# A change to a kernel

A Trainium2 kernel in raw Bass. Each change is traced through the code before it is run; then its result is given, and at the end why.

## The inputs

The reference program's inputs, by name, type and shape:

~~~text
x: float32 [64, 32, 512]
cond_128: float32 [64, 128]
fside_S_0: float32 [32]
L0_cond_W0: float32 [128, 128]
L0_cond_b0: float32 [128]
L0_cond_W1: float32 [128, 128]
L0_cond_b1: float32 [128]
L0_cond_W2: float32 [128, 8]
L0_cond_b2: float32 [8]
L0_cond_weight: float32 [8, 32, 32, 1]
L0_cond_bias_k: float32 [8, 32]
L0_attn_Wq: float32 [512, 512]
L0_attn_Wkv: float32 [512, 32]
L0_attn_Wo: float32 [512, 512]
L0_cond2_weight: float32 [32, 8, 9]
L0_cond2_c_weight: float32 [32, 128]
L0_ffn_W_org: float32 [512, 512]
L0_ffn_lora_down: float32 [8, 512, 64]
L0_ffn_lora_up: float32 [8, 64, 512]
L0_ffn_lora_keys: float32 [8, 128]
L0_ffn_Wq: float32 [128, 512]
~~~

## The kernel

This version passes the check below. Parts that the changes do not touch are left out, as marked.

~~~python
import concourse.bass as bass
from concourse import mybir
from contextlib import ExitStack
F32 = mybir.dt.float32
F32R = mybir.dt.float32r
ALU = mybir.AluOpType
ACT = mybir.ActivationFunctionType
AX = mybir.AxisListType
P = 128
BATCH, SEQ, DIM = 64, 32, 512
TOK = BATCH * SEQ
GROUPS = 8
GT = TOK // GROUPS
GB = GT // SEQ
NQ = GT // P
PH = DIM // P
HEADS, HD = 32, 16
HC = P // HD
PAIRS = GB // 2
EXPERTS, RANK = 8, 64
MIX = 8
HI, LO = 0, 1
# ... lines 23 to 32 left out
KEEP_AT, KEEP_N = columns(KEEP)
WEIGHTS = ["wq", "wo", "wd", "worg", "wu"]
def build(nc, x_d, start_d, keep_d, kvc_d, w_d, swap_d, out_d):
    ctx = ExitStack()
    with ctx:
        def sb(name, shape, dt=F32):
            return ctx.enter_context(nc.sbuf_tensor(name, shape, dt))
        def sem(name):
            return ctx.enter_context(nc.semaphore(name))
        W = {n: sb(n, [P, 2, PH, DIM], F32R) for n in WEIGHTS}
        wkv = sb("wkv", [P, 2, PH, 4, 2 * HD], F32R)
        wconv = sb("wconv", [P, 2, 3, P], F32R)
        keep = sb("keep", [P, KEEP_N])
        c1_y = sb("c1_y", [P, 2, PH, GT], F32R)
        o_h = sb("o_h", [P, 2, PH, GT], F32R)
        q_x = sb("q_x", [P, 2, PH * GT], F32R)
        kdiag = sb("kdiag", [P, 2, HC, GT], F32R)
# ... lines 50 to 55 stand in the diff
        soft = sb("soft", [P, 5, DIM])
        aggb = sb("aggb", [P, TOK])
        ctxb = sb("ctxb", [P, BATCH])
        mixd = sb("mixd", [P, 2, NQ, 4, SEQ], F32R)
        mix_att = sb("mix_att", [P, BATCH // 4, MIX])
        mix_a = sb("mix_a", [P, NQ, SEQ])
        mix_hl = sb("mix_hl", [P, 2, NQ, SEQ], F32R)
        smx = sb("smx", [P, PAIRS, 2 * HC])
        ssum = sb("ssum", [P, PAIRS, 2 * HC])
        srec = sb("srec", [P, PAIRS, 2 * HC])
        ysum = sb("ysum", [P, PH, GB])
        co = sb("co", [P, 4, GB * EXPERTS])
        comx = sb("comx", [P, 3, GB])
        coef = sb("coef", [P, 2, EXPERTS // 2, GB])
        attd = sb("attd", [P, BATCH // 4])
        mixs = sb("mixs", [P, 24])
        keep_bank = sb("keep_bank", [P, SEQ * MIX])
        hmlp = aggb[:, 0:2 * BATCH].rearrange("p (a b) -> p a b", a=2)
        diag_att = aggb[:, DIM:DIM + BATCH // 4 * MIX]
        start = soft[:, 3:5, :].rearrange("p a b -> p (a b)")
        def st(name):
            a, b = START_AT[name]
            return start[:, a:b]
# ... lines 79 to 81 left out
        def q_half(s, k):
            return q_x[:, s, :].rearrange("p (b c s) -> p b c s", b=GB, c=PH)[:, :, 2 * k:2 * k + 2, :]
# ... lines 84 to 87 left out
        def yt_view(q):
            return ytbank[q].rearrange("p (b t o) -> p b t o", b=4, t=PH)
        def y_part(s, q):
            return c1_y[:, s, :, q * P:(q + 1) * P].rearrange("p t (o b) -> p b t o", b=4)
        ones = kp("ones")
        kvt = tmp[:, 0, 0:GT]
        kv_hl = soft[:, 3, :].bitcast(F32R).rearrange("p (s n) -> p s n", s=2)
        vnat = tmp[:, 1, :]
        kv_in = tmp[:, 0, 0:128].rearrange("p (t n) -> p t n", t=PH)
        def pb(name, banks=1):
            return ctx.enter_context(nc.psum_tensor(name, [P, banks, DIM], F32))
        feat, score, aux = pb("feat", 2), pb("score", 2), pb("aux", 2)
        rows = [pb(f"rows{q}") for q in range(NQ)]
        feat, sc = [feat[:, k, :] for k in range(2)], [score[:, k, :] for k in range(2)]
        row = [r[:, 0, :] for r in rows]
        small = aux[:, 1, :]
        ybank = [aux[:, 0, :], feat[0]]
# ... lines 105 to 111 stand in the diff
        out_done = [sem(f"out_done{q}") for q in range(NQ)]
        zeroed = sem("zeroed")
        w_hi, w_lo, kvc_hi, kvc_lo = sem("w_hi"), sem("w_lo"), sem("kvc_hi"), sem("kvc_lo")
        mlp_mm, mlp_act, mixs_dve, mixs_exp, bank_kept = (sem("mlp_mm"), sem("mlp_act"), sem("mixs_dve"),
                                                          sem("mixs_exp"), sem("bank_kept"))
        ctx_mm, ctx_done = sem("ctx_mm"), sem("ctx_done")
        agg_outer, agg_mm, agg_done = sem("agg_outer"), sem("agg_mm"), sem("agg_done")
        mix_prod, mix_red, mix_split, mix_ready = (sem("mix_prod"), sem("mix_red"), sem("mix_split"),
                                                   sem("mix_ready"))
        x_hi, x_lo = sem("x_hi"), sem("x_lo")
        c1_mm, c1_t, c1_hi, c1_lo = sem("c1_mm"), sem("c1_t"), sem("c1_hi"), sem("c1_lo")
        kv_mm, kv_t, kv_hi, kv_lo, v_tr, v_ready = (sem("kv_mm"), sem("kv_t"), sem("kv_hi"), sem("kv_lo"),
                                                    sem("v_tr"), sem("v_ready"))
        q_mm, q_hi, q_lo = sem("q_mm"), sem("q_hi"), sem("q_lo")
        s_mm, s_bias, s_max, s_sub, s_exp, s_sum, s_rec, s_norm, s_tr, p_hi, p_lo = (
            sem("s_mm"), sem("s_bias"), sem("s_max"), sem("s_sub"), sem("s_exp"), sem("s_sum"),
            sem("s_rec"), sem("s_norm"), sem("s_tr"), sem("p_hi"), sem("p_lo"))
        av_mm, o_hi, o_lo = sem("av_mm"), sem("o_hi"), sem("o_lo")
        wo_mm, x1_add = sem("wo_mm"), sem("x1_add")
        xph_hi, xph_lo = sem("xph_hi"), sem("xph_lo")
        y_mm, y_t, yt_mm, y_sum, y_hi, y_lo = sem("y_mm"), sem("y_t"), sem("yt_mm"), sem("y_sum"), sem("y_hi"), sem("y_lo")
        co_mm, co_dve, co_exp = sem("co_mm"), sem("co_dve"), sem("co_exp")
        h_mm, h_t, h_hi, h_lo = sem("h_mm"), sem("h_t"), sem("h_hi"), sem("h_lo")
        out_mm, out_add = sem("out_mm"), sem("out_add")
        swap_out = [sem(f"swap_out{q}") for q in range(NQ)]
        swap_rows = [swap_d[q].rearrange("t i m j -> (i m) t j") for q in range(NQ)]
        swap_cols = [swap_d[q].rearrange("t i m j -> (t i) (m j)") for q in range(NQ)]
# ... lines 139 to 174 stand in the diff
            def load_x(g):
                sp.dma_start(xin[:].rearrange("p (q c) -> p q c", q=NQ),
# ... lines 177 to 189 stand in the diff
                    sp.dma_start(out_g[:, bass.ds(b, 1), q].squeeze(1), x1[:, q, :]).then_inc(out_done[q], 16)
                for q in range(NQ):
# ... lines 192 to 217 stand in the diff
        @block.tensor
        def _(pe):
            def split_mm(out, a_hi, a_lo, b_hi, b_lo, first, last):
                pe.matmul(out, a_hi, b_hi, start=first, stop=False)
                pe.matmul(out, a_hi, b_lo, start=False, stop=False)
                return pe.matmul(out, a_lo, b_hi, start=False, stop=last)
            pe.wait_ge(zeroed, 3)
            pe.wait_ge(start_in, 16)
            pe.matmul(small[:, 0:BATCH], st("w0"), st("condT"), start=True, stop=True).then_inc(mlp_mm, 1)
            pe.matmul(sc[0][:, 0:BATCH], st("cwT"), st("condT"), start=True, stop=True).then_inc(ctx_mm, 1)
            pe.wait_ge(mlp_act, 1)
            pe.matmul(small[:, 0:BATCH], st("w1"), hmlp[:, 0, :], start=True, stop=True).then_inc(mlp_mm, 1)
            pe.wait_ge(mlp_act, 2)
            pe.matmul(small[0:BATCH, 0:MIX], hmlp[:, 1, :], st("w2"), start=True, stop=True).then_inc(mlp_mm, 1)
            pe.wait_ge(mixs_dve, 7)
            pe.matmul(small[:, 0:NB4 * MIX], st("sel")[0:BATCH, :], diag_att[0:BATCH, :],
                      start=True, stop=True).then_inc(mlp_mm, 1)
            def agg_part(c):
                pe.wait_ge(agg_outer, c + 1)
                if c == 0:
                    pe.wait_ge(keep_in, 16)
                    pe.wait_ge(ctx_done, 1)
                if c >= 2:
                    pe.wait_ge(agg_done, c - 1)
                pe.matmul(sc[c % 2], ones, soft[:, c % 2, :], start=True, stop=True).then_inc(agg_mm, 1)
            def mix(g):
                pe.wait_ge(x_hi, g + 1)
                pe.wait_ge(x_lo, NQ * (g + 1))
                pe.wait_ge(mix_ready, g + 1)
                for k in range(2):
                    for t in range(2 * k, 2 * k + 2):
                        for q in range(NQ):
# ... lines 250 to 252 left out
                            mm = split_mm(feat[k][:, at:at + P], xs[HI], xs[LO], ms[HI], ms[LO], True, True)
                    mm.then_inc(c1_mm, 1)
            def kv_and_q(g):
                pe.wait_ge(kvc_hi, 1)
                pe.wait_ge(kvc_lo, 1)
                for t in range(PH):
# ... lines 259 to 262 left out
                    mm = split_mm(small[:, 0:GT], ws[HI], ws[LO], c1_y[:, HI, t, :], c1_y[:, LO, t, :],
                                  t == 0, t == PH - 1)
                mm.then_inc(kv_mm, 1)
                pe.wait_ge(w_hi, PH)
                pe.wait_ge(w_lo, PH)
                for c in range(PH):
                    for t in range(PH):
                        ws = [W["wq"][:, s, t, c * P:(c + 1) * P] for s in (HI, LO)]
                        at = (c % 2) * GT
                        mm = split_mm(feat[c // 2][:, at:at + GT], ws[HI], ws[LO],
                                      c1_y[:, HI, t, :], c1_y[:, LO, t, :], t == 0, t == PH - 1)
                    if c % 2:
                        mm.then_inc(q_mm, 1)
            def scores(g, p):
# ... lines 277 to 282 left out
                for b in (2 * p, 2 * p + 1):
# ... lines 284 to 286 left out
                    mm = split_mm(sc[p % 2][:, at:at + GT], qs[HI], qs[LO], ks[HI], ks[LO], True, True)
                mm.then_inc(s_mm, 1)
            def attend(b):
                pe.wait_ge(v_ready, b + 1)
                for q in range(NQ):
                    pe.wait_ge(p_hi, PAIRS * b + 2 * q + 2)
                    pe.wait_ge(p_lo, PAIRS * b + 2 * q + 2)
                    for m in range(4):
# ... lines 295 to 297 left out
                        mm = split_mm(avbank[q][:, m // 2, m % 2 * GT:(m % 2 + 1) * GT],
                                      vs[HI], vs[LO], ps[HI], ps[LO], True, True)
                    mm.then_inc(av_mm, 1)
            def out_proj(b):
                pe.wait_ge(w_hi, 2 * PH)
                pe.wait_ge(w_lo, 2 * PH)
                for q in range(NQ):
                    pe.wait_ge(o_hi, 2 * (NQ * b + q + 1))
                    pe.wait_ge(o_lo, 2 * (NQ * b + q + 1))
                    for c in range(PH):
                        os = [o_h[:, s, c, q * P:(q + 1) * P] for s in (HI, LO)]
                        mm = split_mm(row[q], os[HI], os[LO], W["wo"][:, HI, c, :], W["wo"][:, LO, c, :],
                                      c == 0, c == PH - 1)
                    mm.then_inc(wo_mm, 1)
            def conv(b, with_front):
                for q in range(NQ):
                    pe.wait_ge(xph_hi, NQ * b + q + 1)
                    pe.wait_ge(xph_lo, NQ * b + q + 1)
                    if q == 1 and with_front:
                        pe.wait_ge(q_hi, 2 * (b + 1) + 1)
                        pe.wait_ge(q_lo, 2 * (b + 1) + 1)
                    for k in range(3):
                        xs = [xphase[:, s, 4 * q:4 * q + 4, k:k + P] for s in (HI, LO)]
                        mm = split_mm(ybank[q], wconv[:, HI, k, :], wconv[:, LO, k, :], xs[HI], xs[LO],
                                      k == 0, k == 2)
                    mm.then_inc(y_mm, 1)
            def transpose_y(b, with_front):
                for q in range(NQ):
# ... lines 326 to 328 left out
                    for m in range(4):
                        mm = pe.transpose(ytbank[q][:, m * P:(m + 1) * P], tmp[:, q, m * P:(m + 1) * P], kp("ident"))
                    mm.then_inc(yt_mm, 1)
            def coef_query(b):
                pe.wait_ge(y_sum, NQ * (b + 1))
                for t in range(PH):
                    mm = pe.matmul(small[:, 0:GB], kp("wq2")[:, t * P:(t + 1) * P], ysum[:, t, :],
                                   start=(t == 0), stop=(t == PH - 1))
                mm.then_inc(co_mm, 1)
            def coef_scores(b):
                pe.wait_ge(co_dve, CO * b + 2)
                pe.matmul(small[:, 64:64 + GB * EXPERTS], ones, co[:, 1, :], start=True, stop=True)\
                  .then_inc(co_mm, 1)
            def lora_down(b, k):
                pe.wait_ge(w_hi, 3 * PH)
                pe.wait_ge(w_lo, 3 * PH)
                pe.wait_ge(y_hi, NQ * (b + 1))
                pe.wait_ge(y_lo, NQ * (b + 1))
                for e in (2 * k, 2 * k + 1):
                    for t in range(PH):
                        ws = [W["wd"][:, s, t, e * P:(e + 1) * P] for s in (HI, LO)]
                        at = (e % 2) * GT
# ... lines 351 to 360 stand in the diff
                             t == 0, False)
# ... lines 362 to 378 stand in the diff
                if p == 0:
                    pe.wait_ge(agg_done, 4)
                scores(0, p)
            with pe.Fori(1, GROUPS) as g:
                attend(g - 1)
                mix(g)
                out_proj(g - 1)
                kv_and_q(g)
                conv(g - 1, True)
                scores(g, 0)
# ... lines 389 to 424 stand in the diff
                copy(q_x[:, HI, :], xin[:]).then_inc(x_hi, 1)
            def aggb_copy(c):
                act.wait_ge(agg_mm, c + 1)
                copy(aggb[:, c * DIM:(c + 1) * DIM], sc[c % 2]).then_inc(agg_done, 1)
            def c1_split(g):
                for k in range(2):
# ... lines 431 to 442 stand in the diff
            def probs_split(g, p):
                act.wait_ge(s_tr, PAIRS * g + p + 1)
                copy(probsT[:, HI, 2 * p:2 * p + 2].rearrange("p a b c -> p (a b c)"),
                     soft[:, 3 + p % 2, :]).then_inc(p_hi, 1)
            def o_split(b):
                for q in range(NQ):
# ... lines 449 to 463 stand in the diff
                               scale=1.0 / (SEQ * 128.0 ** 0.5)).then_inc(co_exp, 1)
            def h_split(b):
                for k in range(2):
# ... lines 467 to 540 stand in the diff
                return pool.tensor_tensor(out, whole, hi.bitcast(F32), ALU.subtract)
            pool.memset(kdiag[:].bitcast(F32).rearrange("p a b c -> p (a b c)"), 0.0).then_inc(zeroed, 1)
            pool.memset(vdiag[:].bitcast(F32).rearrange("p s b z c d -> p (s b z c d)"), 0.0).then_inc(zeroed, 1)
            pool.memset(xphase[:, :, :, 0:P + 2:P + 1].bitcast(F32), 0.0).then_inc(zeroed, 1)
            def split_weight(n):
                pool.wait_ge(w_hi, n + 1)
                pool.wait_ge(w_lo, n)
                w = W[WEIGHTS[n // PH]]
                lo_of(w[:, LO, n % PH, :], stage(n), w[:, HI, n % PH, :]).then_inc(w_lo, 1)
            def x_split(g):
                pool.wait_ge(x_hi, g + 1)
                for q in range(NQ):
                    sl = slice(q * DIM, (q + 1) * DIM)
                    lo_of(q_x[:, LO, sl], xin[:, sl], q_x[:, HI, sl]).then_inc(x_lo, 1)
            def mix_product(g):
                for q in range(NQ):
                    last = pool.tensor_tensor(
# ... lines 558 to 561 left out
            def mix_diag(g):
                pool.wait_ge(mix_split, 2 * (g + 1))
                pool.tensor_tensor(
                    mixd[:].rearrange("p s q m o -> p (s q) m o"),
                    mix_hl[:].bitcast(F32).rearrange("p s q o -> p (s q) o").unsqueeze(2)
                    .to_broadcast((P, 2 * NQ, 4, SEQ)),
                    kp("lane").unsqueeze(1).unsqueeze(3).to_broadcast((P, 2 * NQ, 4, SEQ)),
                    ALU.mult).then_inc(mix_ready, 1)
            def c1_split(g):
                for k in range(2):
                    pool.wait_ge(c1_hi, 2 * g + k + 1)
                    sl = [c1_y[:, s, 2 * k:2 * k + 2, :].rearrange("p a b -> p (a b)") for s in (HI, LO)]
                    lo_of(sl[LO], tmp[:, k, :], sl[HI]).then_inc(c1_lo, 1)
            def v_spread(g):
                pool.wait_ge(zeroed, 3)
# ... lines 577 to 583 left out
            def heads(ap):
                return ap.rearrange("p (h k) -> p h k", k=SEQ)
            def s_subtract(g, p):
                pool.wait_ge(s_max, PAIRS * g + p + 1)
# ... lines 588 to 590 left out
            def s_normalize(g, p):
                pool.wait_ge(s_rec, PAIRS * g + p + 1)
                s = heads(soft[:, p % 3, :])
                pool.tensor_tensor(s, s, srec[:, p, :].unsqueeze(2).to_broadcast((P, 2 * HC, SEQ)),
                                   ALU.mult).then_inc(s_norm, 1)
            def xph_split(b):
                for q in range(NQ):
                    pool.wait_ge(xph_hi, NQ * b + q + 1)
                    lo_of(xphase[:, LO, 4 * q:4 * q + 4, 1:P + 1],
                          xin[:, q * DIM:(q + 1) * DIM].rearrange("p (b j) -> p b j", b=4),
                          xphase[:, HI, 4 * q:4 * q + 4, 1:P + 1]).then_inc(xph_lo, 1)
            def h_split(b):
                for k in range(2):
                    pool.wait_ge(h_hi, 2 * b + k + 1)
                    sl = [o_h[:, s, 2 * k:2 * k + 2, :].rearrange("p a b -> p (a b)") for s in (HI, LO)]
                    lo_of(sl[LO], tmp[:, k, :], sl[HI]).then_inc(h_lo, 1)
            pool.wait_ge(kvc_hi, 1)
            lo_of(wkv[:, LO], kv_in.unsqueeze(2).to_broadcast((P, PH, 4, 2 * HD)), wkv[:, HI])
# ... lines 609 to 630 stand in the diff
            s_normalize(0, 0)
            s_subtract(0, 2)
            s_normalize(0, 1)
# ... lines 634 to 649 stand in the diff
                s_subtract(g, 2)
                s_normalize(g, 1)
                s_subtract(g, 3)
                s_normalize(g, 2)
                h_split(g - 1)
                s_normalize(g, 3)
                if not last:
                    pool.wait_ge(s_tr, PAIRS * g + 2)
                    mix_product(g + 1).then_inc(mix_prod, 1)
                    x_split(g + 1)
                    mix_diag(g + 1)
            with pool.Fori(1, GROUPS - 1) as g:
                body(g, False)
            body(GROUPS - 1, True)
            b = GROUPS - 1
            xph_split(b)
            h_split(b)
        @block.vector
        def _(dve):
            add, sub, mult = ALU.add, ALU.subtract, ALU.mult
            def heads(ap):
                return ap.rearrange("p (h k) -> p h k", k=SEQ)
            def split_weight(n):
                dve.wait_ge(w_hi, n + 1)
                w = W[WEIGHTS[n // PH]]
                dve.tensor_tensor(w[:, LO, n % PH, :], stage(n), w[:, HI, n % PH, :].bitcast(F32), sub)\
                   .then_inc(w_lo, 1)
            dve.wait_ge(start_in, 16)
            dve.tensor_copy(keep_bank[:], st("bank_w")).then_inc(bank_kept, 1)
            dve.wait_ge(ctx_mm, 1)
            dve.tensor_scalar(ctxb[:], sc[0][:, 0:BATCH], st("fside"), None, add).then_inc(ctx_done, 1)
# ... lines 681 to 683 left out
            dve.wait_ge(mlp_mm, 3)
            dve.tensor_tensor(lg[:, 0:MIX], small[0:B, 0:MIX], st("b2")[0:B, :], add).then_inc(mixs_dve, 1)
            dve.wait_ge(mixs_dve, 1)
            dve.tensor_reduce(lg[:, 16:17], lg[:, 0:MIX], AX.X, ALU.max).then_inc(mixs_dve, 1)
            dve.wait_ge(mixs_dve, 2)
            dve.tensor_scalar(lg[:, 0:MIX], lg[:, 0:MIX], lg[:, 16:17], None, sub).then_inc(mixs_dve, 1)
            dve.wait_ge(mixs_exp, 1)
            dve.tensor_reduce(lg[:, 17:18], lg[:, 8:8 + MIX], AX.X, add).then_inc(mixs_dve, 1)
            dve.wait_ge(mixs_dve, 4)
            dve.reciprocal(lg[:, 18:19], lg[:, 17:18]).then_inc(mixs_dve, 1)
            dve.wait_ge(mixs_dve, 5)
            dve.tensor_scalar(lg[:, 0:MIX], lg[:, 8:8 + MIX], lg[:, 18:19], None, mult).then_inc(mixs_dve, 1)
            dve.wait_ge(mixs_dve, 6)
            dve.tensor_tensor(diag_att[0:B, :].rearrange("p (q k) -> p q k", k=MIX),
                              lg[:, 0:MIX].unsqueeze(1).to_broadcast((B, NB4, MIX)),
                              st("qmask")[0:B, :].unsqueeze(2).to_broadcast((B, NB4, MIX)), mult)\
               .then_inc(mixs_dve, 1)
            dve.wait_ge(mlp_mm, 4)
            dve.tensor_copy(mix_att[:], small[:, 0:NB4 * MIX].rearrange("p (q k) -> p q k", k=MIX))\
               .then_inc(mixs_dve, 1)
            dve.wait_ge(mixs_dve, 8)
# ... lines 705 to 716 left out
            for q in range(NQ):
                last = dve.tensor_tensor(
# ... lines 719 to 739 left out
            def kv(g):
                dve.wait_ge(kv_mm, g + 1)
                dve.tensor_scalar(kvt, small[:, 0:GT], kp("kvscale"), None, mult).then_inc(kv_t, 1)
                dve.wait_ge(kv_hi, g + 1)
                dve.tensor_tensor(kv_hl[:, LO, :], kvt, kv_hl[:, HI, :].bitcast(F32), sub).then_inc(kv_lo, 1)
                dve.wait_ge(kv_lo, g + 1)
                dve.transpose(vnat, kv_hl.bitcast(F32).rearrange("p s n -> p (s n)")).then_inc(v_tr, 1)
            def q_rest(g):
                for k in range(2):
                    dve.wait_ge(q_hi, 2 * g + k + 1)
                    dve.tensor_tensor(q_half(LO, k), feat[k].rearrange("p (c b s) -> p b c s", c=2, b=GB),
                                      q_half(HI, k).bitcast(F32), sub).then_inc(q_lo, 1)
            def s_biased(g, p, first):
                n = PAIRS * g + p
                dve.wait_ge(s_mm, n + 1)
                if p == 3:
                    dve.wait_ge(s_tr, n - 2)
                elif not first:
                    dve.wait_ge(s_tr, PAIRS * g)
# ... lines 759 to 762 left out
                dve.tensor_reduce(smx[:, p, :], heads(s), AX.X, ALU.max).then_inc(s_max, 1)
            def s_total(g, p):
                n = PAIRS * g + p
                dve.wait_ge(s_exp, n + 1)
                dve.tensor_reduce(ssum[:, p, :], heads(soft[:, p % 3, :]), AX.X, add).then_inc(s_sum, 1)
                dve.wait_ge(s_sum, n + 1)
                dve.reciprocal(srec[:, p, :], ssum[:, p, :]).then_inc(s_rec, 1)
            def s_transpose(g, p, first):
# ... lines 771 to 774 left out
                dve.transpose(soft[:, 3 + p % 2, :], soft[:, p % 3, :]).then_inc(s_tr, 1)
            def probs_rest(g, p):
                dve.wait_ge(p_hi, PAIRS * g + p + 1)
                sl = [probsT[:, s, 2 * p:2 * p + 2].rearrange("p a b c -> p (a b c)") for s in (HI, LO)]
                dve.tensor_tensor(sl[LO], soft[:, 3 + p % 2, :], sl[HI].bitcast(F32), sub).then_inc(p_lo, 1)
            def o_rest(b):
                for q in range(NQ):
                    dve.wait_ge(o_hi, 2 * (NQ * b + q + 1))
                    for half in range(2):
                        dve.tensor_tensor(o_part(LO, half, q), av_part(half, q),
                                          o_part(HI, half, q).bitcast(F32), sub).then_inc(o_lo, 1)
            def attn_residual(b):
                for q in range(NQ):
                    dve.wait_ge(x1_in[q], 16 * (b + 1))
                    dve.wait_ge(wo_mm, NQ * b + q + 1)
                    dve.tensor_tensor(x1[:, q, :], row[q], x1[:, q, :], add).then_inc(x1_add, 1)
            def y_context(b, with_front):
                for q in range(NQ):
                    dve.wait_ge(y_mm, NQ * b + q + 1)
                    if with_front:
                        dve.wait_ge(c1_lo, 2 * (b + 2))
                        dve.wait_ge(v_ready, b + 2)
                    dve.tensor_tensor(
# ... lines 798 to 808 stand in the diff
            def coef_1(b):
                dve.wait_ge(co_mm, 2 * b + 1)
                dve.tensor_copy(co[:, 0, 0:GB], small[:, 0:GB]).then_inc(co_dve, 1)
                dve.wait_ge(co_dve, CO * b + 1)
                dve.tensor_tensor(co[:, 1, :].rearrange("p (b e) -> p b e", e=EXPERTS),
                                  co[:, 0, 0:GB].unsqueeze(2).to_broadcast((P, GB, EXPERTS)),
                                  kp("keysT").unsqueeze(1).to_broadcast((P, GB, EXPERTS)), mult)\
                   .then_inc(co_dve, 1)
            def coef_2(b):
                lg = small[:, 64:64 + GB * EXPERTS].rearrange("p (b e) -> p b e", e=EXPERTS)
                ex = co[:, 3, :].rearrange("p (b e) -> p b e", e=EXPERTS)
                dve.wait_ge(co_mm, 2 * b + 2)
                dve.tensor_reduce(comx[:, 0, :], lg, AX.X, ALU.max).then_inc(co_dve, 1)
                dve.wait_ge(co_dve, CO * b + 3)
                dve.tensor_tensor(co[:, 2, :].rearrange("p (b e) -> p b e", e=EXPERTS), lg,
                                  comx[:, 0, :].unsqueeze(2).to_broadcast((P, GB, EXPERTS)), sub)\
                   .then_inc(co_dve, 1)
                return ex
# ... lines 827 to 841 left out
            def hidden(b):
                for k in range(2):
                    dve.wait_ge(h_mm, 2 * b + k + 1)
                    dve.wait_ge(co_dve, CO * (b + 1))
                    dve.wait_ge(yt_mm, NQ * b + k + 1)
                    dve.tensor_tensor(
                        tmp[:, k, :].rearrange("p (e s b) -> p e s b", s=SEQ, b=4),
                        feat[k].rearrange("p (e s b) -> p e s b", s=SEQ, b=4),
                        coef[:, 1, 2 * k:2 * k + 2, :].rearrange("p e (q b) -> p (e q) b", b=4).unsqueeze(2)
                        .to_broadcast((P, 2 * NQ, SEQ, 4)), mult)\
                       .then_inc(h_t, 1)
            def out_residual(b):
                for q in range(NQ):
                    dve.wait_ge(out_mm, NQ * b + q + 1)
                    dve.wait_ge(xph_in[q], 16 * (b + 1))
                    dve.tensor_tensor(x1[:, q, :], row[q], x1[:, q, :], add).then_inc(out_add, 1)
            c1_bias(0, True)
            kv(0)
            q_rest(0)
            s_biased(0, 0, True)
            s_biased(0, 1, True)
            s_total(0, 0)
            s_biased(0, 2, True)
            s_total(0, 1)
            s_transpose(0, 0, True)
            s_biased(0, 3, True)
            s_total(0, 2)
            s_transpose(0, 1, True)
            probs_rest(0, 0)
            s_total(0, 3)
# ... lines 872 to 877 left out
            def body(g, last):
                o_rest(g - 1)
                c1_bias(g, False)
                attn_residual(g - 1)
                kv(g)
# ... lines 883 to 897 stand in the diff
                hidden(g - 1)
                probs_rest(g, 0)
                probs_rest(g, 1)
                s_total(g, 3)
                s_transpose(g, 2, False)
# ... lines 903 to 907 left out
                out_residual(g - 1)
            with dve.Fori(1, GROUPS - 1) as g:
                body(g, False)
            body(GROUPS - 1, True)
            b = GROUPS - 1
# ... lines 913 to 919 stand in the diff
            hidden(b)
            out_residual(b)
def kernel(**inputs):
    import numpy as np
    import concourse.bacc as bacc
# ... lines 925 to 927 left out
    J = DIM // PH
    def by_phase(rows):
        return rows.reshape(J, PH, -1)
    def cols_by_phase(m):
        return m.reshape(m.shape[0], J, PH).transpose(0, 2, 1).reshape(m.shape[0], DIM)
    def spread_rows(m, n=P):
        return np.broadcast_to(m.reshape(1, -1), (n, m.size))
    x = a["x"].reshape(BATCH // 4, 4, SEQ, DIM).transpose(0, 2, 1, 3).reshape(TOK, DIM)
# ... lines 936 to 972 left out
    start = dict(
        sel=sel, qmask=qmask, condT=a["cond_128"].T, w0=a["L0_cond_W0"], w1=a["L0_cond_W1"], w2=a["L0_cond_W2"],
        b0=a["L0_cond_b0"].reshape(P, 1), b1=a["L0_cond_b1"].reshape(P, 1), b2=spread_rows(a["L0_cond_b2"]),
# ... lines 976 to 979 left out
    keep = dict(
# ... lines 981 to 1003 left out
~~~

## The check

Each version is built for the chip and then run in the instruction-level simulator with its race detector on. The run must end, and the outputs must be finite and agree with the reference within bounds. A version can fail by a data race, a semaphore race, a deadlock, NaN or inf, wrong values, a read of memory that it has not written, or a refusal by the build. The simulator fills memory that was never written with NaN and refuses most reads of bytes that still belong to an earlier tile.

## Change 1, to the kernel above

~~~diff
--- before.py
+++ after.py
@@ -50,6 +50,7 @@
         vdiag = sb("vdiag", [P, 2, GB, 2, 4, HD], F32R)
         probsT = sb("probsT", [P, 2, GB, HC, SEQ], F32R)
         xphase = sb("xphase", [P, 2, GB, P + 2], F32R)
+        staging = sb("staging", [P, 3, DIM])
         xin = sb("xin", [P, NQ * DIM])
         x1 = sb("x1", [P, NQ, DIM])
         tmp = sb("tmp", [P, 2, DIM])
@@ -105,7 +106,7 @@
         ytbank = [feat[1], aux[:, 0, :]]
         avbank = [score, aux]
         start_in, keep_in, kvc_in = sem("start_in"), sem("keep_in"), sem("kvc_in")
-        stage_in = [sem(f"stage_in{u}") for u in range(3)]
+        stage_in = [sem(f"stage_in{u}") for u in range(5)]
         x_in, x1_in = sem("x_in"), [sem(f"x1_in{q}") for q in range(NQ)]
         k_spread = sem("k_spread")
         xph_in = [sem(f"xph_in{q}") for q in range(NQ)]
@@ -139,36 +140,26 @@
         x_g = x_d.rearrange("(g q p) c -> p g q c", q=NQ, p=P)
         out_g = out_d.rearrange("(g q p) c -> p g q c", q=NQ, p=P)
         NW = len(WEIGHTS) * PH
-        EARLY = 12
-        def slot_of(n):
-            return n % 3 if n < EARLY else n % 2
+        SLOTS = 5
         def stage(n):
-            u = slot_of(n)
-            return soft[:, 2, :] if u == 2 else x1[:, u, :]
-        def stage_count(n):
-            return sum(1 for m in range(n + 1) if slot_of(m) == slot_of(n))
+            u = n % SLOTS
+            return staging[:, u, :] if u < 3 else x1[:, u - 3, :]
         NB4 = BATCH // 4
         CO = 9
         block = ctx.enter_context(nc.Block())
         @block.sync
         def _(sp):
             sp.dma_start(start[:, 0:START_N], start_d).then_inc(start_in, 16)
-            sp.dma_start(xin[:].rearrange("p (q c) -> p q c", q=NQ), x_g[:, 0]).then_inc(x_in, 16)
-            sp.dma_start(keep[:], keep_d).then_inc(keep_in, 16)
-            sp.dma_start(tmp[:, 0, :], kvc_d).then_inc(kvc_in, 16)
             def load_weight(n):
-                prev = [m for m in range(n) if slot_of(m) == slot_of(n)]
-                if prev:
-                    sp.wait_ge(w_hi, prev[-1] + 1)
-                    sp.wait_ge(w_lo, prev[-1] + 1)
+                if n >= SLOTS:
+                    sp.wait_ge(w_hi, n - SLOTS + 1)
+                    sp.wait_ge(w_lo, n - SLOTS + 1)
                 name, c = WEIGHTS[n // PH], n % PH
-                sp.dma_start(stage(n), w_d[name][:, c * DIM:(c + 1) * DIM]).then_inc(stage_in[slot_of(n)], 16)
-            def spread_k(g):
-                if type(g) is int and g == 0:
-                    sp.wait_ge(zeroed, 3)
+                sp.dma_start(stage(n), w_d[name][:, c * DIM:(c + 1) * DIM]).then_inc(stage_in[n % SLOTS], 16)
+            def spread_k(g, heads):
                 sp.wait_ge(kv_hi, g + 1)
                 sp.wait_ge(kv_lo, g + 1)
-                for h in range(HC):
+                for h in heads:
                     src = 32 * (h % 4)
                     sp.dma_start(kdiag[HD * h:HD * (h + 1), :, h, :].bitcast(F32),
                                  kv_hl[src:src + HD, :, :].bitcast(F32)).then_inc(k_spread, 16)
@@ -177,13 +168,15 @@
                              x_g[:, bass.ds(g, 1)].squeeze(1)).then_inc(x_in, 16)
             def load_x1(g, q):
                 sp.dma_start(x1[:, q, :], x_g[:, bass.ds(g, 1), q].squeeze(1)).then_inc(x1_in[q], 16)
-            def by_phase(b):
+            def by_phase(b, g=None):
                 for q in range(NQ):
                     sp.wait_ge(x1_add, NQ * b + q + 1)
                     sp.dma_start(swap_rows[q], x1[:, q, :].rearrange("p (t j) -> p t j", t=PH)).then_inc(swap_out[q], 16)
                 for q in range(NQ):
                     sp.wait_ge(swap_out[q], 16 * (b + 1))
                     sp.dma_start(xin[:, q * DIM:(q + 1) * DIM], swap_cols[q]).then_inc(xph_in[q], 16)
+                    if g is not None:
+                        spread_k(g, range(3) if q == 0 else range(3, HC))
             def store(b, last):
                 for q in range(NQ):
                     sp.wait_ge(out_add, NQ * b + q + 1)
@@ -192,26 +185,26 @@
                     sp.wait_ge(out_done[q], 16 * (b + 1))
                     if not last:
                         load_x1(b + 1, q)
-            for n in range(NW):
+            for n in range(17):
                 load_weight(n)
-                if n == 11:
-                    spread_k(0)
-                    sp.wait_ge(x_hi, 1)
-                    sp.wait_ge(x_lo, NQ)
-                    load_x(1)
+            sp.wait_ge(x_hi, 1)
+            sp.wait_ge(x_lo, NQ)
+            load_x(1)
+            sp.wait_ge(zeroed, 3)
+            spread_k(0, range(HC))
+            for n in range(17, NW):
+                load_weight(n)
             sp.wait_ge(w_hi, NW)
             sp.wait_ge(w_lo, NW)
             for q in range(NQ):
                 load_x1(0, q)
             with sp.Fori(1, GROUPS - 1) as g:
-                by_phase(g - 1)
-                spread_k(g)
+                by_phase(g - 1, g)
                 sp.wait_ge(xph_hi, NQ * g)
                 sp.wait_ge(xph_lo, NQ * g)
                 load_x(g + 1)
                 store(g - 1, False)
-            by_phase(GROUPS - 2)
-            spread_k(GROUPS - 1)
+            by_phase(GROUPS - 2, GROUPS - 1)
             store(GROUPS - 2, False)
             by_phase(GROUPS - 1)
             store(GROUPS - 1, True)
@@ -351,10 +344,12 @@
                         mm = split_mm(feat[k][:, at:at + GT], ws[HI], ws[LO],
                                       c1_y[:, HI, t, :], c1_y[:, LO, t, :], t == 0, t == PH - 1)
                 mm.then_inc(h_mm, 1)
-            def base(q):
+            def base(b, q):
                 if q == 0:
                     pe.wait_ge(w_hi, 4 * PH)
                     pe.wait_ge(w_lo, 4 * PH)
+                pe.wait_ge(y_hi, NQ * b + q + 1)
+                pe.wait_ge(y_lo, NQ * b + q + 1)
                 for t in range(PH):
                     ys = [c1_y[:, s, t, q * P:(q + 1) * P] for s in (HI, LO)]
                     split_mm(row[q], ys[HI], ys[LO], W["worg"][:, HI, t, :], W["worg"][:, LO, t, :],
@@ -362,17 +357,18 @@
             def lora_up(b):
                 pe.wait_ge(w_hi, 5 * PH)
                 pe.wait_ge(w_lo, 5 * PH)
-                pe.wait_ge(h_hi, 2 * (b + 1))
-                pe.wait_ge(h_lo, 2 * (b + 1))
-                for q in range(NQ):
-                    for e in range(PH):
-                        hs = [o_h[:, s, e, q * P:(q + 1) * P] for s in (HI, LO)]
-                        mm = split_mm(row[q], hs[HI], hs[LO], W["wu"][:, HI, e, :], W["wu"][:, LO, e, :],
-                                      False, e == PH - 1)
-                    mm.then_inc(out_mm, 1)
-            agg_part(0)
+                for k in range(2):
+                    pe.wait_ge(h_hi, 2 * b + k + 1)
+                    pe.wait_ge(h_lo, 2 * b + k + 1)
+                    for q in range(NQ):
+                        for e in (2 * k, 2 * k + 1):
+                            hs = [o_h[:, s, e, q * P:(q + 1) * P] for s in (HI, LO)]
+                            mm = split_mm(row[q], hs[HI], hs[LO], W["wu"][:, HI, e, :], W["wu"][:, LO, e, :],
+                                          False, e == PH - 1)
+                        if k == 1:
+                            mm.then_inc(out_mm, 1)
             mix(0)
-            for c in range(1, 4):
+            for c in range(4):
                 agg_part(c)
             kv_and_q(0)
             for p in range(PAIRS):
@@ -389,36 +385,35 @@
                 scores(g, 1)
                 transpose_y(g - 1, True)
                 scores(g, 2)
+                base(g - 1, 0)
                 scores(g, 3)
+                base(g - 1, 1)
                 coef_query(g - 1)
                 lora_down(g - 1, 0)
                 coef_scores(g - 1)
                 lora_down(g - 1, 1)
-                base(0)
-                base(1)
                 lora_up(g - 1)
             b = GROUPS - 1
             attend(b)
             out_proj(b)
             conv(b, False)
             transpose_y(b, False)
+            base(b, 0)
+            base(b, 1)
             coef_query(b)
             lora_down(b, 0)
             coef_scores(b)
             lora_down(b, 1)
-            base(0)
-            base(1)
             lora_up(b)
         @block.scalar
         def _(act):
             def copy(out, in_):
                 return act.activation(out, in_, ACT.Copy)
-            act.wait_ge(mlp_mm, 1)
-            act.activation(hmlp[:, 0, :], small[:, 0:BATCH], ACT.Gelu, bias=st("b0")).then_inc(mlp_act, 1)
-            act.wait_ge(mlp_mm, 2)
-            act.activation(hmlp[:, 1, :], small[:, 0:BATCH], ACT.Gelu, bias=st("b1")).then_inc(mlp_act, 1)
+            act.dma_start(xin[:].rearrange("p (q c) -> p q c", q=NQ), x_g[:, 0]).then_inc(x_in, 16)
+            act.dma_start(tmp[:, 0, :], kvc_d).then_inc(kvc_in, 16)
+            act.dma_start(keep[:], keep_d).then_inc(keep_in, 16)
             def split_weight(n):
-                act.wait_ge(stage_in[slot_of(n)], 16 * stage_count(n))
+                act.wait_ge(stage_in[n % SLOTS], 16 * (n // SLOTS + 1))
                 copy(W[WEIGHTS[n // PH]][:, HI, n % PH, :], stage(n)).then_inc(w_hi, 1)
             def x_split(g):
                 act.wait_ge(x_in, 16 * (g + 1))
@@ -431,12 +426,12 @@
                     act.wait_ge(c1_t, 2 * g + k + 1)
                     copy(c1_y[:, HI, 2 * k:2 * k + 2, :].rearrange("p a b -> p (a b)"),
                          tmp[:, k, :]).then_inc(c1_hi, 1)
-            def kvq_split(g):
+            def kv_split(g):
                 act.wait_ge(kv_t, g + 1)
                 copy(kv_hl[:, HI, :], kvt).then_inc(kv_hi, 1)
-                for k in range(2):
-                    act.wait_ge(q_mm, 2 * g + k + 1)
-                    copy(q_half(HI, k), feat[k].rearrange("p (c b s) -> p b c s", c=2, b=GB)).then_inc(q_hi, 1)
+            def q_split(g, k):
+                act.wait_ge(q_mm, 2 * g + k + 1)
+                copy(q_half(HI, k), feat[k].rearrange("p (c b s) -> p b c s", c=2, b=GB)).then_inc(q_hi, 1)
             def exp(g, p):
                 act.wait_ge(s_sub, PAIRS * g + p + 1)
                 act.activation(soft[:, p % 3, :], soft[:, p % 3, :], ACT.Exp).then_inc(s_exp, 1)
@@ -449,15 +444,13 @@
                     act.wait_ge(av_mm, NQ * b + q + 1)
                     for half in range(2):
                         copy(o_part(HI, half, q), av_part(half, q)).then_inc(o_hi, 1)
-            def xph_split(b):
-                for q in range(NQ):
-                    act.wait_ge(xph_in[q], 16 * (b + 1))
-                    copy(xphase[:, HI, 4 * q:4 * q + 4, 1:P + 1],
-                         xin[:, q * DIM:(q + 1) * DIM].rearrange("p (b j) -> p b j", b=4)).then_inc(xph_hi, 1)
-            def y_split(b):
-                for q in range(NQ):
-                    act.wait_ge(yt_mm, NQ * b + q + 1)
-                    copy(y_part(HI, q), yt_view(q)).then_inc(y_hi, 1)
+            def xph_split(b, q):
+                act.wait_ge(xph_in[q], 16 * (b + 1))
+                copy(xphase[:, HI, 4 * q:4 * q + 4, 1:P + 1],
+                     xin[:, q * DIM:(q + 1) * DIM].rearrange("p (b j) -> p b j", b=4)).then_inc(xph_hi, 1)
+            def y_split(b, q):
+                act.wait_ge(yt_mm, NQ * b + q + 1)
+                copy(y_part(HI, q), yt_view(q)).then_inc(y_hi, 1)
             def coef_exp(b):
                 act.wait_ge(co_dve, CO * b + 4)
                 act.activation(co[:, 3, :], co[:, 2, :], ACT.Exp,
@@ -467,74 +460,77 @@
                     act.wait_ge(h_t, 2 * b + k + 1)
                     copy(o_h[:, HI, 2 * k:2 * k + 2, :].rearrange("p a b -> p (a b)"),
                          tmp[:, k, :]).then_inc(h_hi, 1)
+            def front_and_back(g):
+                b = g - 1
+                o_split(b)
+                c1_split(g)
+                kv_split(g)
+                q_split(g, 0)
+                xph_split(b, 0)
+                q_split(g, 1)
+                xph_split(b, 1)
+                y_split(b, 0)
+                exp(g, 0)
+                y_split(b, 1)
+                exp(g, 1)
+                exp(g, 2)
+                probs_split(g, 0)
+                coef_exp(b)
+                probs_split(g, 1)
+                exp(g, 3)
+                h_split(b)
+                probs_split(g, 2)
+                probs_split(g, 3)
             act.wait_ge(kvc_in, 16)
             copy(wkv[:, HI], kv_in.unsqueeze(2).to_broadcast((P, PH, 4, 2 * HD)))
             copy(wconv[:, HI].rearrange("p a b -> p (a b)"), tmp[:, 0, 128:512]).then_inc(kvc_hi, 1)
+            act.wait_ge(mlp_mm, 1)
+            act.activation(hmlp[:, 0, :], small[:, 0:BATCH], ACT.Gelu, bias=st("b0")).then_inc(mlp_act, 1)
+            split_weight(0)
+            act.wait_ge(mlp_mm, 2)
+            act.activation(hmlp[:, 1, :], small[:, 0:BATCH], ACT.Gelu, bias=st("b1")).then_inc(mlp_act, 1)
+            split_weight(1)
             x_split(0)
-            for n in range(3):
-                split_weight(n)
+            split_weight(2)
             act.wait_ge(mixs_dve, 3)
             act.activation(mixs[0:BATCH, 8:8 + MIX], mixs[0:BATCH, 0:MIX], ACT.Exp).then_inc(mixs_exp, 1)
-            split_weight(3)
+            for n in range(3, 9):
+                split_weight(n)
             aggb_copy(0)
             c1_split(0)
-            for n in range(PH, 2 * PH):
+            for n in range(9, 12):
                 split_weight(n)
             for c in range(1, 4):
                 aggb_copy(c)
-            kvq_split(0)
-            for n in range(2 * PH, EARLY):
+            kv_split(0)
+            for n in range(12, 17):
                 split_weight(n)
+            q_split(0, 0)
+            q_split(0, 1)
             exp(0, 0)
             exp(0, 1)
+            act.wait_ge(s_mm, PAIRS)
+            x_split(1)
             exp(0, 2)
             probs_split(0, 0)
             exp(0, 3)
             probs_split(0, 1)
             probs_split(0, 2)
             probs_split(0, 3)
-            for n in range(EARLY, NW):
+            for n in range(17, NW):
                 split_weight(n)
-            act.wait_ge(s_mm, PAIRS)
-            x_split(1)
             with act.Fori(1, GROUPS - 1) as g:
-                o_split(g - 1)
-                c1_split(g)
-                kvq_split(g)
-                xph_split(g - 1)
-                exp(g, 0)
-                y_split(g - 1)
-                exp(g, 1)
-                exp(g, 2)
-                probs_split(g, 0)
-                exp(g, 3)
-                coef_exp(g - 1)
-                probs_split(g, 1)
-                h_split(g - 1)
-                probs_split(g, 2)
-                probs_split(g, 3)
+                front_and_back(g)
                 x_split(g + 1)
-            g = GROUPS - 1
-            o_split(g - 1)
-            c1_split(g)
-            kvq_split(g)
-            xph_split(g - 1)
-            exp(g, 0)
-            y_split(g - 1)
-            exp(g, 1)
-            exp(g, 2)
-            probs_split(g, 0)
-            exp(g, 3)
-            coef_exp(g - 1)
-            probs_split(g, 1)
-            h_split(g - 1)
-            probs_split(g, 2)
-            probs_split(g, 3)
-            o_split(g)
-            xph_split(g)
-            y_split(g)
-            coef_exp(g)
-            h_split(g)
+            front_and_back(GROUPS - 1)
+            b = GROUPS - 1
+            o_split(b)
+            for q in range(NQ):
+                xph_split(b, q)
+            for q in range(NQ):
+                y_split(b, q)
+            coef_exp(b)
+            h_split(b)
         @block.gpsimd
         def _(pool):
             def lo_of(out, whole, hi):
@@ -609,22 +605,23 @@
             lo_of(wconv[:, LO].rearrange("p a b -> p (a b)"), tmp[:, 0, 128:512],
                   wconv[:, HI].rearrange("p a b -> p (a b)")).then_inc(kvc_lo, 1)
             x_split(0)
+            for n in range(PH, 8):
+                split_weight(n)
+            mix_diag(0)
+            pool.wait_ge(mixs_dve, 10)
             for c in range(4):
-                pool.wait_ge(mixs_dve, 10)
-                pool.wait_ge(mix_red, 1)
                 if c >= 2:
                     pool.wait_ge(agg_mm, c - 1)
                 pool.tensor_tensor(
                     soft[:, c % 2, :].rearrange("p (q n) -> p q n", q=4),
                     attd[:, 4 * c:4 * c + 4].unsqueeze(2).to_broadcast((P, 4, P)),
                     st("bank_bias").unsqueeze(1).to_broadcast((P, 4, P)), ALU.mult).then_inc(agg_outer, 1)
-                if c == 0:
-                    mix_diag(0)
-            c1_split(0)
-            for n in range(PH, 2 * PH):
+                if c == 1:
+                    c1_split(0)
+            for n in range(8, 12):
                 split_weight(n)
             v_spread(0)
-            for n in range(2 * PH, EARLY):
+            for n in range(12, 16):
                 split_weight(n)
             s_subtract(0, 0)
             s_subtract(0, 1)
@@ -634,16 +631,16 @@
             s_subtract(0, 3)
             s_normalize(0, 2)
             s_normalize(0, 3)
+            x_split(1)
             pool.wait_ge(s_tr, 2)
             mix_product(1).then_inc(mix_prod, 1)
-            for n in range(EARLY, NW):
+            mix_diag(1)
+            for n in range(16, NW):
                 split_weight(n)
-            x_split(1)
-            mix_diag(1)
             def body(g, last):
                 c1_split(g)
+                xph_split(g - 1)
                 v_spread(g)
-                xph_split(g - 1)
                 s_subtract(g, 0)
                 s_subtract(g, 1)
                 s_normalize(g, 0)
@@ -798,11 +795,12 @@
                         tmp[:, q, :].rearrange("p (b j) -> p b j", b=4), ybank[q].rearrange("p (b j) -> p b j", b=4),
                         ctxb[:, bass.ds(b * GB + 4 * q, 4)].unsqueeze(2).to_broadcast((P, 4, P)), add)\
                        .then_inc(y_t, 1)
-            def y_rest(b):
-                for q in range(NQ):
-                    dve.wait_ge(yt_mm, NQ * b + q + 1)
-                    dve.wait_ge(y_hi, NQ * b + q + 1)
-                    dve.tensor_tensor(y_part(LO, q), yt_view(q), y_part(HI, q).bitcast(F32), sub).then_inc(y_lo, 1)
+            def y_rest(b, q):
+                dve.wait_ge(yt_mm, NQ * b + q + 1)
+                dve.wait_ge(y_hi, NQ * b + q + 1)
+                dve.tensor_tensor(y_part(LO, q), yt_view(q), y_part(HI, q).bitcast(F32), sub).then_inc(y_lo, 1)
+            def y_total(b):
+                for q in range(NQ):
                     dve.tensor_reduce(ysum[:, :, 4 * q:4 * q + 4],
                                       ytbank[q].rearrange("p (b t o) -> p t b o", b=4, t=PH), AX.X, add)\
                        .then_inc(y_sum, 1)
@@ -883,15 +881,17 @@
                 q_rest(g)
                 y_context(g - 1, True)
                 s_biased(g, 0, False)
+                y_rest(g - 1, 0)
                 s_biased(g, 1, False)
-                y_rest(g - 1)
+                y_rest(g - 1, 1)
+                y_total(g - 1)
+                s_total(g, 0)
                 s_biased(g, 2, False)
-                s_total(g, 0)
                 coef_1(g - 1)
                 s_total(g, 1)
                 s_transpose(g, 0, False)
+                coef_2(g - 1)
                 s_biased(g, 3, False)
-                coef_2(g - 1)
                 s_transpose(g, 1, False)
                 s_total(g, 2)
                 coef_3(g - 1)
@@ -913,7 +913,9 @@
             o_rest(b)
             attn_residual(b)
             y_context(b, False)
-            y_rest(b)
+            y_rest(b, 0)
+            y_rest(b, 1)
+            y_total(b)
             coef_1(b)
             coef_2(b)
             coef_3(b)
~~~

### Trace

1. The diff, in order.
 - SBUF gains `staging` [P,3,512] fp32, 6144 B per partition. `stage_in` grows from 3 semaphores to 5.
 - `stage(n)` uses slot n % 5: three in `staging`, two in `x1`. `soft[:, 2]` is no longer a weight slot.
 - SP: x, keep and kvc loads leave. `spread_k` takes a head range and is interleaved into `by_phase`. Startup becomes 17 weights, `load_x(1)`, `spread_k(0)`, 3 weights.
 - PE: `base(b, q)` gains y waits and moves between scores. `lora_up` is split by k. `agg_part(0)` follows `mix(0)`.
 - ACT: the three loads arrive; `kvq_split`, `xph_split` and `y_split` are cut up; startup and loop are reordered.
 - Pool: startup is reordered, the `mix_red` wait goes, and `xph_split` precedes `v_spread`.
 - DVE: `y_rest` is per q, `y_total` is separate, and coefficient and score steps move.

2. Space. The five W tensors take 81920 B; wkv and wconv 7168; c1_y, o_h, q_x 24576; kdiag 16384; vdiag 8192; probsT 16384; xphase 8320; staging 6144; xin, x1, tmp 12288; soft 10240; aggb 8192. The small ones are 256+2048+512+256+512+768+128+1024+96+256+64+96+1024 = 7040. The sum is 206848 B against about 212,800 usable, leaving about 5,950 B for `keep`, or about 1,490 columns. The visible tables are ident 128, ones 128, wq2 512, keysT 8, plus narrow lane and scale columns. `KEEP_N` itself is in left-out lines, so the total stays open; the visible part fits.

3. Weight ring. Load n=5 reuses slot 0 after `w_hi`≥1 and `w_lo`≥1; n=10 after 6 and 6; n=19 after 15 and 15. ACT waits `16 * (n // SLOTS + 1)`: 16 for n=0, 32 for n=5, 64 for n=19. Could two DMAs in flight feed one slot's semaphore? The second is issued only after ACT's copy of the first, itself behind the full 16. Pool waits `w_lo >= n`, so its first one, n=4, follows all four other increments. DVE's weight calls are left out; Pool covers 4..19, as before. `x1` is reloaded only after `w_hi` and `w_lo` reach 20.

4. Startup, first half: does ACT block ahead of something it needs? It splits 3..8 before `aggb_copy(0)`. Load 8 needs `w_hi` 4 and `w_lo` 4. DVE's splits 0..3 are unseen, but earlier ACT needed load 6 (`w_lo` 4) before `kv_hi`, while DVE's printed run from `c1_bias(0, True)` through `kv(0)` is contiguous. They therefore precede that run. Pool does 4..7 with `w_hi` 8 reached, then `mix_diag(0)`; PE runs `mix(0)`, then `agg_part(0)`. Pool writes outer 0 and 1 before `c1_split(0)`, so `agg_mm` reaches 1, ACT passes `aggb_copy(0)` and gives `c1_hi`. Outer 2 and 3 follow `agg_mm` 1 and 2. No cycle.

5. Second half. ACT 9..11 need `w_lo` up to 7, present. Load 16 needs `w_lo` 12, which Pool's 8..11 give before `v_spread(0)`. SP reaches `load_x(1)` and `spread_k(0)`, still behind `zeroed` 3, `kv_hi` 1, `kv_lo` 1. ACT 12..16 come after `kv_split(0)`, so the spread is not held back. Loads 17..19 need `w_lo` 13..15, and Pool does 12..15 before the scores. Pool's 16 needs `w_hi` 17, already done.

6. The removed `mix_red` wait: can Pool overwrite `soft[:, 0]` or `soft[:, 1]` under the mix reduction? `mix_diag(0)` now comes first with `pool.wait_ge(mix_split, 2 * (g + 1))`, and the split consumes the reduced mix. Its exact DVE lines are left out; the data dependence places the reduction before the split. `mixs_dve` 10 remains for `attd`.

7. Moved loads. `xin`, `tmp[:, 0]` and `keep` have no earlier user. ACT waits `kvc_in` 16 and `x_in` 16, and PE waits `keep_in` 16. ACT's queue may issue a plain DMA; the Trainium skill's DMA page puts HWDGE on SP and ACT. SP's second `x_in` load follows `x_hi` 1 and `x_lo` 2, so counts do not mix.

8. `x_split(1)` on ACT before `exp(0, 2)` rewrites `q_x`. It waits `s_mm` 4. Scores 2 and 3 reuse the `sc` banks drained by `s_biased` 0 and 1, neither of which needs exp 2. Pool's low half waits `x_hi` 2, hence the same point. Pool's `mix_diag(1)` ahead of weights 16..19 needs the mix split of group 1. Those DVE lines are unseen; no printed dependence leads from there to `w_lo` 17.

9. Loop trip g=1, SP and ACT. SP loads q0 of `xin`, then waits `kv_hi` 2 and `kv_lo` 2 before q1. ACT's `kv_split(1)` precedes `xph_split(0, 0)`, and DVE's `kv` precedes `q_rest`, so both arrive. `q_split(g, 1)` waits for `xph_in[0]`, which only needs `attn_residual`, earlier on DVE. Heads 0..2 plus 3..7 give the same eight increments of 16. Pool's `xph_split` before `v_spread` needs only ACT; `y_context` waits for `v_ready` afterwards.

10. PSUM. Conv q=1 writes `feat[0]` after `q_hi` and `q_lo` 2g+1, exactly `q_split(g, 0)` and its remainder; ACT may then read `feat[1]`, a different bank. `y_total` reads `feat[1]` and `aux[:, 0]` late. Could `lora_down` overwrite `feat[1]` meanwhile? `coef_query` waits `y_sum` 2(b+1) earlier on PE. `y_rest(b, q)` waits `y_hi`, so ACT has finished that bank.

11. `base(b, 0)` starts `row[0]` before scores 3. Does DVE still read the attention row there? `y_hi` 2b+1 depends on conv, `xph`, swap and `x1_add`, which closes it. The q=1 wait is 2b+2 on both. `lora_up` then interleaves `row[0]` and `row[1]`, separate banks, start False, stop only at e=3; `out_mm` rises once per q at k=1, after all four e. Both halves of h are awaited: 2b+1, then 2b+2 (15 and 16 at b=7).

12. DVE, ACT, PE and Pool cycle at a middle trip. PE: scores 0, 1, transposes, scores 2, base 0 (needs `y_rest` 0, after `s_biased` 0), scores 3 (needs `s_biased` 1), base 1, query. DVE `coef_1` follows `s_biased` 2, and `coef_2` follows `s_transpose(g, 0)`. ACT `probs_split(g, 0)` needs `s_tr` 4g+1, present before `coef_2`; `coef_exp` needs `co_dve` 9b+4, from `coef_2`. `s_biased` 3 waits `s_tr` 4g+1 and does not need `probs_split(g, 1)`. Pool's norm 1 needs `s_total` 1, before `coef_2`. The order is acyclic; the tail for b=7 is plainly sequential.

13. Weighing. No fault follows from the printed lines. The riskiest new access is the early `base` write into `row[q]`, closed by `pe.wait_ge(y_hi, NQ * b + q + 1)` and its y_lo twin. What remains open is the unseen `KEEP_N` and the unseen DVE startup lines. The forecast is a pass.

Verdict before the run: it passes the check (chance of passing: 80 in 100).

### Result

The version failed with a data race.

~~~text
RaceCondition: Single-core race (core 0)
READ(keep) without proper synchronization with prior op WRITE(keep) that updates keep_in to 16, but this READ only waited on keep_in >= 0. The prior op is SDMA packets on HWDGE queue of Activation (qActDynamicHW) engines 0,1,2,3,4,5,6,7,8,9,10,11,12,13,14,15 (#2 on engine 0).
Prior Instruction I-990 : ACT DMACopy out=[dt.float32@keep_set:[[1043, 128], [1, 1043]]] in=[dt.float32@in_keep_set:[[1043, 128], [1, 1043]]] queue=qActDynamicHW mode=Copy oob_is_err=True cce_op=AluOpType.bypass single_packet=False ant_dge_precooked=True  update:S[keep_in]+=16
Current Instruction I-1260 :  PL TensorTensor wait:S[mix_split]>=2 out=[dt.float32r@mixd_set:[[512, 128], [1, 512]]] in=[dt.float32@mix_hl_set:[[128, 128], [32, 4], [0, 4], [1, 32]], dt.float32@keep_set+261:[[1043, 128], [0, 4], [1, 4], [0, 32]]] op=AluOpType.mult  update:S[mix_ready]++1
~~~

## Trying a fix

The WRITE is ACT's `act.dma_start(keep[:], keep_d)`, which raises `keep_in` to 16. The READ is Pool's `mix_diag(0)`, taking `kp("lane")` from `keep`. Its printed wait, `mix_split`>=2, carries no count of `keep_in`, hence the reported 0. Step 7 named only PE's wait, but `mix_diag(0)` precedes `agg_part(0)`. Before the change `mix_diag(0)` followed `mixs_dve` 10 and `mix_red` 1, and `keep` was loaded ahead of kvc on SP; which of these covered the read likely rests on left-out lines. The moved load exposed it. Pool must wait `keep_in` 16. Placed before `mix_diag(0)`, that wait also reaches `mix(0)` through `mix_ready` and DVE's `c1_bias(0, True)` through `c1_mm`, which formerly followed PE's keep wait.

~~~diff
--- before.py
+++ after.py
@@ -608,4 +608,5 @@
             for n in range(PH, 8):
                 split_weight(n)
+            pool.wait_ge(keep_in, 16)
             mix_diag(0)
             pool.wait_ge(mixs_dve, 10)
~~~

The only DMA on `keep_in` adds 16, so the wait covers the whole load and cannot hang: ACT issues it before any wait. Later Pool reads follow in program order, and `mix_ready` passes the ordering to PE and on to DVE. No count or space changes. What remains is a second fault that the early stop hid, in the reordered loop or in a left-out read of `keep` on DVE. The traced order gives neither, so a pass is more likely. Chance of passing: 79 in 100.

The patched version passed the check.

The run confirms that Pool's wait cures the reported pair; the patched version was not run on a chip. It gives up no part of the change: Pool halts just before the call that needs the table. That the wait reaches DVE through `c1_mm` is a guess, since `c1_bias` is left out. "likely rests on left-out lines" is too broad: the load order and the `kvc_in` and `kvc_hi` waits are printed. Issuing `keep` before kvc on ACT is another place, but it is untried, and it would lean on the kvc count as the kernel above likely did.

## Why change 1 failed

The rule is that a read is ordered after a load issued by SP or ACT, as all loads here are, by a wait on that load's full count, or by a wait on an increment that itself comes after the load's writes.

In the kernel above, SP issued `keep` before kvc on one queue. Pool waits `kvc_hi`, which ACT raises after `kvc_in` 16. The Trainium skill's page "DMA: Bandwidth & Descriptors" says that each engine's semaphore increment lands only after that engine's earlier writes, and that a 128-partition load uses all 16 engines. The kvc count therefore likely covered `keep` too. No run isolates this, and left-out DVE lines behind `mixs_dve` 10 may have given a second cover. The change issues kvc first, so its count says nothing about `keep`, and it moves `mix_diag(0)` ahead of the `mixs_dve` wait.

A chip could be harmed: only the full 16 means all data landed, so `mixd` could be built from stale lane masks. Usual timing may hide it.

The trace in hindsight. Step 7 went wrong. It wrote "ACT waits `kvc_in` 16 and `x_in` 16, and PE waits `keep_in` 16" and treated PE's wait as enough for `keep`, without listing the other readers. It also missed that the two loads had swapped order.

Step 4 put `mix_diag(0)` before PE's `agg_part(0)`, whose wait comes too late to help Pool, since `mix(0)` itself waits for `mix_ready`. Step 6 examined the removed `mix_red` wait only for overwriting `soft`, not for what else `mix_diag(0)` reads. Step 13 then said that no fault follows from the printed lines, although `mix_diag`, its one wait and the new place of the `keep` load are all printed. That nothing behind `mix_split` waits for `keep` is shown by the message alone, since the DVE lines that raise it are left out.

Step 2 left the space total open. Its 206848 B recounts correctly; the message's 1043 columns add 4172 B, giving 211020 B against about 212,800 B. The patched version adds one wait and no space.

To carry over. When a load moves to another queue or changes place among its neighbours, list every engine that reads its buffer and find the wait, on the load itself or on an increment that comes after it, that puts each read after the load. A wait on a different load issued later may have been the only cover.
